# Scalar-and-vector graph message passing with tensor-product node update and normalisation

A Trainium2 kernel in raw Bass, and a series of changes to it. Each change is traced through the code, then its result is given.

The kernel first sorts edge records by the 128-node block of `src` into a DRAM table, then gathers `x` rows for the records and sums edge features per 128-node block into `sums` with one-hot matmuls. It then runs NU node blocks through a software pipeline. For each block the tensor engine turns the sums, forms the messages and fills PSUM banks with products (`product_s` in banks 0 and 1, `product_u` in banks 2 and 3). The scalar engine copies, scales and takes square roots, gpsimd adds pairs and builds the gram, and the vector engine reduces and normalises each block into `xall`, which is then stored. Buffers such as `rr`, `xs_low` and `agg` come in pairs chosen by block parity, and hand-written semaphore counts order every engine, including vector instructions that reuse a buffer of an earlier vector instruction.

## The inputs

The reference program's inputs, by name, type and shape:

~~~text
x: float32 [6250, 160]
src: int32 [206250]
dst: int32 [206250]
edge_attr_4: float32 [206250, 4]
node_vec1: float32 [6250, 1]
L0_gnn_Wm_ss: float32 [64, 64]
L0_gnn_Wm_vv: float32 [32, 64]
L0_gnn_Wm_sv: float32 [64, 32]
L0_gnn_Wm_vs: float32 [32, 32]
L0_gnn_Lm_s: float32 [64, 64]
L0_gnn_Lm_v: float32 [32, 32]
L0_gnn_Wu_ss: float32 [64, 64, 64]
L0_gnn_Wu_vv: float32 [32, 32, 64]
L0_gnn_Wu_sv: float32 [64, 32, 32]
L0_gnn_Wu_vs: float32 [32, 64, 32]
L0_gnn_Lu_s: float32 [64, 64]
L0_gnn_Lu_v: float32 [32, 32]
~~~

## The kernel

This version passes the check below.

~~~python
from contextlib import ExitStack
import concourse.bass as bass
from concourse import mybir
P = 128
LANE = 4
HALF = LANE // 2
SUPER = P * HALF
SHIFT = SUPER.bit_length() - 1
BITS = P.bit_length() - 1
STEP = 13
FIRST_STEPS = (5, 12)
CHUNK_STEPS = 27
REC = 6
RING = 4
S, V = 64, 32
D = S + 3 * V
SR, VR = 2 * D, 2 * D + 3 * S
SUMS = VR + V
SUMS_A = SUMS // 2
BANK = 512
ZSS, ZU = S * S // BANK, V * V // BANK
PAIRS = ZSS // 2
SRING = URING = 2
PAIR_AT = (0, 1, 2, 1)
PRODS = 4
REGION = 17752
EPS = 1e-5
INV_SQRT3, INV8, INV_SQRT32 = 0.5773502691896258, 0.125, 0.17677669529663687
INV64, INV32, INV_SQRT2048 = 0.015625, 0.03125, 0.022097086912079608
ALU = mybir.AluOpType
ACT = mybir.ActivationFunctionType
F32, BF16 = mybir.dt.float32, mybir.dt.bfloat16
I32, U32, U16 = mybir.dt.int32, mybir.dt.uint32, mybir.dt.uint16
AX_X = mybir.AxisListType.X
ds = bass.ds
def spread(ap, axis, n):
    ap = ap.unsqueeze(axis)
    shape = list(ap.shape)
    shape[axis] = n
    return ap.to_broadcast(shape)
def gnn_kernel(nc, x, src, dst, attr, node_vec, Wm_ss, Wm_vv, Wm_sv, Wm_vs, Lm_s, Lm_v,
               Wu_ss, Wu_vv, Wu_sv, Wu_vs, Lu_s, Lu_v, out):
    N, E = x.shape[0], src.shape[0]
    NB = -(-N // P)
    NK = NB + 1 + (NB + 1) % 2
    NU = NB + NB % 2
    NTAIL = N - (NB - 1) * P
    STEPS = -(-(-(-E // P)) // STEP)
    STEPS += STEPS % 2
    COLS = STEPS * STEP
    CHUNK = CHUNK_STEPS * STEP
    chunks = []
    while not chunks or sum(chunks[-1]) < STEPS:
        at = sum(chunks[-1]) if chunks else 0
        n = FIRST_STEPS[len(chunks)] if len(chunks) < len(FIRST_STEPS) else CHUNK_STEPS
        chunks.append((at, min(n, STEPS - at)))
    FULL = E // COLS
    REST = E - FULL * COLS
    assert FULL == P - 1 and 0 < REST < COLS and NB < NU <= NK
    GROUPS = -(-(P * COLS // SUPER + NK) // (2 * RING)) * 2 * RING
    BATCHES = GROUPS // 2
    assert GROUPS % 2 == 0 and GROUPS // 2 <= BANK and NB <= BATCHES // RING
    SLOTS = GROUPS * SUPER
    table = nc.dram_tensor("edge_table", (SLOTS, REC), F32, kind="Internal").ap()
    batches_of_table = table.rearrange("(q h p j) w -> q p h (j w)", h=2, p=P, j=HALF)
    ctx = ExitStack()
    with ctx:
        def sb(name, shape, dt=F32):
            return ctx.enter_context(nc.sbuf_tensor(name, shape, dt))
        def sem(name):
            return ctx.enter_context(nc.semaphore(name))
        xall = sb("xall", [P, NU, D])
        sums = sb("sums", [P, NK, SUMS])
        residual = xall[:, NB, :]
        ident = sb("ident", [P, P])
        iota = sb("iota", [P, P])
        region = sb("region", [P, REGION])
        place = [0]
        def carve(shape, dt=F32):
            n = 1
            for d in shape:
                n *= d
            words = n if dt in (F32, I32, U32) else -(-n // 2)
            v = region[:, place[0]:place[0] + words]
            place[0] += -(-words // 8) * 8
            assert place[0] <= REGION, place[0]
            if dt is not F32:
                v = v.bitcast(dt)[:, 0:n]
            if len(shape) == 2:
                v = v.rearrange("p (a b) -> p a b", b=shape[1])
            if len(shape) == 3:
                v = v.rearrange("p (a b c) -> p a b c", b=shape[1], c=shape[2])
            return v
        group_bucket = region[:, REGION - GROUPS:REGION].bitcast(I32)
        row_i = carve([COLS], I32)
        col_i = carve([COLS], I32)
        attr_s = carve([COLS, 4])
        block_b = carve([COLS], BF16)
        slot = carve([COLS])
        ones_row = carve([CHUNK])
        same = [carve([CHUNK], U16) for _ in range(2)]
        scan = [carve([CHUNK]) for _ in range(2)]
        junk = [slot.bitcast(BF16)[:, h * COLS:(h + 1) * COLS] for h in range(2)]
        FILL = SLOTS // P // 16
        assert FILL * 16 * P == SLOTS
        W0 = FIRST_STEPS[0] * STEP
        in_sums = sums[:, :, :].rearrange("p b c -> p (b c)")
        first_same, first_keep, first_scan = [in_sums[:, n * NK * (W0 + 1):(n + 1) * NK * (W0 + 1)] for n in range(3)]
        raw_u1 = xall[:, :, :].rearrange("p b d -> p (b d)")[:, 0:V * V]
        empty = carve([FILL, REC])
        bucket_no = carve([NK])
        count = carve([NK])
        total_i = carve([NK], I32)
        groups_f = carve([NK])
        first_group = carve([NK])
        before = carve([NK])
        ones_mat = carve([P])
        lower = carve([P])
        first_col = carve([1])
        group_no = carve([GROUPS])
        started = carve([GROUPS])
        stage_rec = [carve([STEP, REC]) for _ in range(2)]
        stage_slot = [carve([STEP], I32) for _ in range(2)]
        assert place[0] <= REGION - GROUPS, place[0]
        place[0] = 0
        rec = [carve([LANE, REC]) for _ in range(RING)]
        feat = [carve([LANE, SUMS]) for _ in range(RING)]
        hot = [carve([LANE, P]) for _ in range(RING)]
        vprod = [carve([LANE, 3 * V]) for _ in range(RING)]
        WEIGHTS = S * S // 2 + V * V + V * V // P * S + 4 * D + 3 * V
        AT_WEIGHTS = REGION - GROUPS - WEIGHTS
        assert place[0] <= AT_WEIGHTS, place[0]
        place[0] = AT_WEIGHTS
        w_ss = carve([S * S // 2])
        w_u1 = carve([V * V])
        w_vv = carve([V * V // P, S])
        w_lm = carve([D])
        w_wm = carve([D])
        w_sv01 = carve([3 * V])
        w_sv2 = carve([D])
        w_lin = carve([D])
        assert place[0] == REGION - GROUPS
        flip = carve([6 * P])
        stats = carve([6])
        moments = carve([2])
        std = carve([1])
        rstd = carve([1])
        place[0] = 0
        blk_sum = carve([SUMS])
        blk_x = [carve([D]) for _ in range(2)]
        xs_low = [carve([P]) for _ in range(2)]
        xs_high = [carve([P]) for _ in range(2)]
        xv_t = [carve([P]) for _ in range(2)]
        agg = [carve([D]) for _ in range(2)]
        a0_t = [carve([P]) for _ in range(2)]
        gram = carve([V * V])
        gram_t = [carve([BANK]) for _ in range(2)]
        gtmp = carve([V * V])
        rr = [carve([D]) for _ in range(2)]
        prod_ss = [carve([BANK]) for _ in range(PRODS)]
        pair = [carve([BANK]) for _ in range(3)]
        prod_u = carve([3 * (BANK // V) * 2 * V])
        assert place[0] <= AT_WEIGHTS, place[0]
        psum = ctx.enter_context(nc.psum_tensor("psum", [P, 8, BANK], F32))
        s_passed = sem("wait_passed")
        s_pad = sem("edge_pads_cleared")
        s_edges = sem("edges_loaded")
        s_attr = sem("attributes_loaded")
        s_x = sem("x_loaded")
        s_const = sem("constants_ready")
        s_empty = sem("empty_records_ready")
        s_table = sem("table_cleared")
        s_v = sem("vector_chain")
        s_count = sem("edges_counted")
        s_prefix = sem("prefixes_ready")
        s_start = sem("group_starts_ready")
        s_startT = sem("group_starts_turned")
        s_began = sem("started_ready")
        s_gb = sem("group_buckets_summed")
        s_slots = sem("slots_ready")
        s_scan = sem("scan_chain")
        s_staged = sem("records_staged")
        s_scattered = [sem(f"records_scattered{h}") for h in range(2)]
        s_first = sem("first_piece_chain")
        s_sums0 = sem("sums_cleared")
        s_rec = [sem(f"records_loaded{r}") for r in range(RING)]
        s_xg = [sem(f"x_gathered{r}") for r in range(RING)]
        s_xd = sem("x_times_dist_ready")
        s_vp = sem("v_products_ready")
        s_xr = sem("edge_features_ready")
        s_grp = sem("group_summed")
        s_added = sem("groups_added")
        s_w = sem("weights_cleared")
        s_raw = sem("raw_weight_loaded")
        s_turned = sem("raw_weight_reordered")
        s_wload = sem("weights_loaded")
        s_wready = sem("weights_ready")
        s_blk = sem("block_staged")
        s_t = sem("block_turned")
        s_tt = sem("turned_block_copied")
        s_ag = sem("messages_summed")
        s_agc = sem("messages_copied")
        s_a0 = sem("a0_turned")
        s_a0c = sem("a0_turned_copied")
        s_zs = sem("u0_bank_ready")
        s_sfree = sem("u0_banks_used")
        s_zu = sem("u1_bank_ready")
        s_ufree = sem("u1_banks_used")
        s_pair = sem("u0_pairs_added")
        s_tree = sem("u0_tree_chain")
        s_red = sem("products_reduced")
        s_g = sem("gram_chain")
        s_gt = sem("gram_turned")
        s_gtc = sem("gram_turned_copied")
        s_u = sem("update_summed")
        s_main = sem("block_products_done")
        s_y = sem("norm_chain")
        s_var = sem("variance_ready")
        s_std = sem("deviation_ready")
        s_done = sem("block_done")
        s_store = sem("stored")
        CONSTS = 11
        block = ctx.enter_context(nc.Block())
        def weight_loads():
            for h in range(2):
                yield (w_ss[h * S:h * S + S, :].rearrange("p (z k) -> p z k", k=BANK),
                       Wu_ss.rearrange("u v w -> u (v w)").rearrange("u (z h k) -> u z h k", h=2, k=BANK)[:, :, h, :])
            yield w_vv, Wu_vv.rearrange("u v w -> (u v) w").rearrange("(c p) w -> p c w", p=P)
            yield w_lm[0:S, 0:S], Lm_s
            yield w_wm[0:S, 0:S], Wm_ss
            for i in range(2):
                yield w_sv01[S * i:S * i + S, V * i:V * i + V], Wm_sv
            yield w_sv2[0:S, S + 2 * V:D], Wm_sv
            yield w_sv2[S:S + V, 0:S], Wm_vv
            yield w_lin[0:S, 0:S], Lu_s
            for i in range(3):
                c = slice(S + V * i, S + V * i + V)
                yield w_lm[i:3 * V:3, c], Lm_v
                yield w_wm[i:3 * V:3, c], Wm_vs
                yield w_lin[i:3 * V:3, c], Lu_v
        WLOADS = len(list(weight_loads()))
        @block.sync
        def _(sp):
            sp.sem_inc(s_count, 2)
            for s in (s_scan, s_gt, s_gtc, s_main, s_done):
                sp.sem_inc(s, 1)
            sp.wait_ge(s_pad, 1)
            for tile_, dram in ((row_i, src), (col_i, dst)):
                sp.dma_start(tile_[0:FULL, :], dram[0:FULL * COLS].rearrange("(p t) -> p t", t=COLS)).then_inc(s_edges, 16)
                sp.dma_start(tile_[FULL:P, 0:REST], dram[FULL * COLS:E].rearrange("(p t) -> p t", p=1)).then_inc(s_edges, 16)
            sp.dma_start(attr_s[0:FULL, :, :], attr[0:FULL * COLS, :].rearrange("(p t) w -> p t w", t=COLS)).then_inc(s_attr, 16)
            sp.dma_start(attr_s[FULL:P, 0:REST, :], attr[FULL * COLS:E, :].rearrange("(p t) w -> p t w", p=1)).then_inc(s_attr, 16)
            sp.wait_ge(s_empty, 3)
            rows = SLOTS // P
            flat = table.rearrange("(p r) w -> p r w", r=rows)
            for c in range(rows // FILL):
                sp.dma_start(flat[:, c * FILL:(c + 1) * FILL, :], empty).then_inc(s_table, 16)
            with nc.allow_non_contiguous_dma(reason="small weights"):
                sp.dma_start(raw_u1[0:S, :], Wu_sv.rearrange("u v w -> u (v w)")).then_inc(s_raw, 16)
                sp.dma_start(raw_u1[S:P, :].rearrange("p (u w) -> p u w", w=V), Wu_vs.rearrange("u v w -> v u w")).then_inc(s_raw, 16)
            for h in range(2):
                sp.wait_ge(s_scattered[h], 16 * STEP * (STEPS // 2))
            def load_records(i):
                for r in range(RING):
                    if type(i) is not int:
                        sp.wait_ge(s_grp, (i - 1) * 2 * RING + 2 * r + 2)
                    sp.dma_start(rec[r].rearrange("p (h j) w -> p h (j w)", h=2),
                                 batches_of_table[ds(i * RING + r, 1)].rearrange("q p h f -> (q p) h f")).then_inc(s_rec[r], 16)
            load_records(0)
            sp.wait_ge(s_w, 1)
            with nc.allow_non_contiguous_dma(reason="small weights"):
                for to, frm in weight_loads():
                    sp.dma_start(to, frm).then_inc(s_wload, 16)
            sp.wait_ge(s_turned, 1)
            sp.wait_ge(s_const, CONSTS)
            sp.dma_start(xall[0:NTAIL, NB - 1, :], x[(NB - 1) * P:N, :]).then_inc(s_x, 16)
            with sp.Fori(1, NB) as i:
                load_records(i)
                sp.dma_start(xall[:, ds(i - 1, 1), :].rearrange("p o d -> p (o d)"), x[ds((i - 1) * P, P), :]).then_inc(s_x, 16)
            with sp.Fori(NB, BATCHES // RING) as i:
                load_records(i)
            pairs = NU // 2
            with sp.Fori(0, pairs - 1) as i:
                sp.wait_ge(s_done, 2 * i + 3)
                sp.dma_start(out[ds(i * 2 * P, 2 * P), :].rearrange("(b p) d -> p b d", p=P),
                             xall[:, ds(i * 2, 2), :]).then_inc(s_store, 16)
            sp.wait_ge(s_done, NU + 1)
            stores = pairs - 1
            for b in range(NU - 2, NB):
                n = min(P, N - b * P)
                sp.dma_start(out[b * P:b * P + n, :], xall[0:n, b, :]).then_inc(s_store, 16)
                stores += 1
            sp.wait_ge(s_store, 16 * stores)
        @block.gpsimd
        def _(pool):
            g = nc.gpsimd
            g.iota(iota[:, :], [[1, P]], base=0, channel_multiplier=0, allow_small_or_imprecise_dtypes=True).then_inc(s_const, 1)
            g.iota(bucket_no, [[1, NK]], base=0, channel_multiplier=0, allow_small_or_imprecise_dtypes=True).then_inc(s_const, 1)
            g.iota(group_no, [[1, GROUPS]], base=0, channel_multiplier=0, allow_small_or_imprecise_dtypes=True).then_inc(s_const, 1)
            g.memset(ones_mat, 1.0).then_inc(s_const, 1)
            g.memset(ones_row, 1.0).then_inc(s_const, 1)
            pool.wait_ge(s_const, 5)
            g.affine_select(out=lower, in_=ones_mat, pattern=[[1, P]], compare_op=ALU.is_gt, fill=0.0,
                            base=0, channel_multiplier=-1).then_inc(s_const, 1)
            g.affine_select(out=ident[:, :], in_=ones_mat, pattern=[[1, P]], compare_op=ALU.is_equal, fill=0.0,
                            base=0, channel_multiplier=-1).then_inc(s_const, 1)
            g.memset(xall[:, NB - 1, :], 0.0).then_inc(s_const, 1)
            g.memset(residual[:, :], 2.0).then_inc(s_const, 1)
            pool.wait_ge(s_const, 9)
            g.affine_select(out=residual[:, 0:S], in_=residual[:, 0:S], pattern=[[-1, S]], compare_op=ALU.is_equal, fill=0.0,
                            base=0, channel_multiplier=1).then_inc(s_const, 1)
            residual_v = residual[:, S:D].rearrange("p (i w) -> p i w", i=3)
            g.affine_select(out=residual_v, in_=residual_v, pattern=[[-1, 3], [-3, V]], compare_op=ALU.is_equal, fill=0.0,
                            base=0, channel_multiplier=1).then_inc(s_const, 1)
            pool.wait_ge(s_table, 16 * (SLOTS // P // FILL))
            with pool.Fori(0, STEPS // 2) as i:
                for h in range(2):
                    pool.wait_ge(s_staged, i * 2 + h + 1)
                    pool.sem_inc(s_passed, 1)
                    for j in range(STEP):
                        g.indirect_dma_start(
                            out=table, out_offset=bass.IndirectOffsetOnAxis(ap=stage_slot[h][:, j:j + 1].bitcast(U32), axis=0),
                            in_=stage_rec[h][:, j, :], in_offset=None).then_inc(s_scattered[h], 16)
            with pool.Fori(0, BATCHES // RING) as i:
                for r in range(RING):
                    pool.wait_ge(s_rec[r], i * 16 + 16)
                    pool.sem_inc(s_passed, 1)
                    for j in range(LANE):
                        g.indirect_dma_start(
                            out=feat[r][:, j, 0:D], out_offset=None, in_=x,
                            in_offset=bass.IndirectOffsetOnAxis(ap=rec[r][:, j, 4:5].bitcast(U32), axis=0)).then_inc(s_xg[r], 16)
            with pool.Fori(0, NU // 2) as i:
                for p in range(2):
                    xv = blk_x[p][:, S:D].rearrange("p (u i) -> p u i", i=3)
                    a1 = agg[p][:, S:D].rearrange("p (i v) -> p i v", i=3)
                    b = i * 2 + p
                    def add_pair(k):
                        if k == 0:
                            pool.wait_ge(s_tree, b * 4 + 4)
                        if k == 3:
                            pool.wait_ge(s_tree, b * 4 + 5)
                        pool.wait_ge(s_sfree, b * ZSS + 2 * k + 2 + SRING)
                        g.tensor_tensor(pair[PAIR_AT[k]], prod_ss[2 * k % PRODS], prod_ss[2 * k % PRODS + 1], ALU.add).then_inc(s_pair, 1)
                    gm, gt = gram.rearrange("p (u v) -> p u v", v=V), gtmp.rearrange("p (u v) -> p u v", v=V)
                    pool.wait_ge(s_agc, b + 1)
                    pool.wait_ge(s_gt, b * 2 + 1)
                    for c in range(3):
                        if c == 2:
                            add_pair(1)
                            pool.wait_ge(s_g, b * 5 + 3)
                        g.tensor_tensor(gt if c else gm, spread(xv[:, :, c], 2, V), spread(a1[:, c, :], 1, V), ALU.mult).then_inc(s_g, 1)
                        if c:
                            if c == 2:
                                pool.wait_ge(s_pair, b * PAIRS + 2 + PRODS // 2)
                                g.tensor_tensor(pair[0], pair[0], pair[1], ALU.add).then_inc(s_tree, 1)
                            add_pair(2 * c - 2)
                            pool.wait_ge(s_g, b * 5 + 2 * c)
                            g.tensor_tensor(gm, gm, gt, ALU.add).then_inc(s_g, 1)
                    add_pair(3)
        @block.scalar
        def _(act):
            a = nc.scalar
            act.wait_ge(s_attr, 32)
            act.wait_ge(s_edges, 64)
            def stage(i):
                for h in range(2):
                    cols = ds(i * 2 * STEP + h * STEP, STEP)
                    act.wait_ge(s_slots, i * 2 + h + 1)
                    if type(i) is not int:
                        act.wait_ge(s_scattered[h], i * 16 * STEP)
                    a.activation(stage_rec[h][:, :, 0:4], attr_s[:, cols, :], ACT.Copy)
                    a.activation(stage_rec[h][:, :, 4].bitcast(I32), col_i[:, cols], ACT.Copy)
                    a.activation(stage_rec[h][:, :, 5], row_i[:, cols], ACT.Copy)
                    a.activation(stage_slot[h], slot[:, cols], ACT.Copy).then_inc(s_staged, 1)
            stage(0)
            with act.Fori(1, STEPS // 2) as i:
                stage(i)
            act.wait_ge(s_raw, 32)
            act.wait_ge(s_w, 1)
            a.activation(w_u1.rearrange("p (w v) -> p w v", v=V), raw_u1.rearrange("p (v w) -> p w v", w=V), ACT.Copy,
                         scale=INV_SQRT2048).then_inc(s_turned, 1)
            def times_dist(i):
                for r in range(RING):
                    act.wait_ge(s_xg[r], i * 16 * LANE + 16 * LANE)
                    for j in range(LANE):
                        last = a.activation(feat[r][:, j, D:2 * D], feat[r][:, j, 0:D], ACT.Copy, scale=rec[r][:, j, 3:4])
                    last.then_inc(s_xd, 1)
            with act.Fori(0, BATCHES // RING // 2) as i:
                times_dist(i)
            act.wait_ge(s_wload, 16 * WLOADS)
            a.activation(w_ss, w_ss, ACT.Copy, scale=INV64)
            a.activation(w_vv, w_vv, ACT.Copy, scale=INV_SQRT3 * INV32)
            a.activation(w_sv01, w_sv01, ACT.Copy, scale=INV8)
            a.activation(w_sv2[0:S, :], w_sv2[0:S, :], ACT.Copy, scale=INV8)
            a.activation(w_sv2[S:S + V, :], w_sv2[S:S + V, :], ACT.Copy, scale=INV_SQRT3 * INV_SQRT32)
            for w in (w_lm, w_wm, w_lin):
                a.activation(w[0:S, 0:S], w[0:S, 0:S], ACT.Copy, scale=INV8)
                last = a.activation(w[0:3 * V, S:D], w[0:3 * V, S:D], ACT.Copy, scale=INV_SQRT32)
            last.then_inc(s_wready, 1)
            with act.Fori(BATCHES // RING // 2, BATCHES // RING) as i:
                times_dist(i)
            act.wait_ge(s_added, GROUPS + 2 * RING)
            act.wait_ge(s_x, 16 * NB)
            for h in range(2):
                for z in (xs_low[h][S:P, :], xs_high[h][0:S, :], a0_t[h][0:S, :]):
                    a.activation(z, ident[0:S, :], ACT.Copy, scale=0.0)
            def multiply(b, p, *banks):
                for n in banks:
                    act.wait_ge(s_pair, b * PAIRS + n // 2 + 1)
                    act.wait_ge(s_zs, b * ZSS + n + 1)
                    for k in range(BANK // S):
                        at = n * (BANK // S) + k
                        last = a.activation(prod_ss[n % PRODS][:, k * S:(k + 1) * S], psum[:, n % SRING, k * S:(k + 1) * S], ACT.Copy,
                                            scale=agg[p][:, at:at + 1])
                    last.then_inc(s_sfree, 1)
            def stage_block(b, p):
                if not (type(b) is int and b == 0):
                    act.wait_ge(s_t, b)
                a.activation(blk_sum, sums[:, ds(b, 1), :].rearrange("p o c -> p (o c)"), ACT.Copy)
                if not (type(b) is int and b == 0):
                    act.wait_ge(s_main, b)
                a.activation(blk_x[p], xall[:, ds(b, 1), :].rearrange("p o c -> p (o c)"), ACT.Copy).then_inc(s_blk, 1)
            def copy_turned(b, p):
                act.wait_ge(s_t, b + 1)
                a.activation(xs_low[p][0:S, :], psum[0:S, 5, 3 * P:BANK], ACT.Copy)
                a.activation(xs_high[p][S:P, :], psum[0:S, 5, 3 * P:BANK], ACT.Copy)
                a.activation(flip[:, 0:P], psum[:, 5, 2 * P:3 * P], ACT.Copy)
                a.activation(flip[0:S, P:3 * P], psum[0:S, 5, 0:2 * P], ACT.Copy)
                a.activation(flip[0:3 * V, 3 * P:6 * P], psum[0:3 * V, 4, 0:3 * P], ACT.Copy)
                a.activation(xv_t[p][0:3 * V, :], psum[0:3 * V, 4, 3 * P:BANK], ACT.Copy).then_inc(s_tt, 1)
            def copy_messages(b, p):
                act.wait_ge(s_ag, b + 1)
                if not (type(b) is int and b == 0):
                    act.wait_ge(s_sfree, (b - 1) * ZSS + SRING)
                a.activation(agg[p], psum[:, 6, 0:D], ACT.Copy).then_inc(s_agc, 1)
            def copy_a0(b, p):
                act.wait_ge(s_a0, b + 1)
                a.activation(a0_t[p][S:P, :], psum[0:S, 6, D:D + P], ACT.Copy).then_inc(s_a0c, 1)
            def gram_copies(b):
                for h in range(2):
                    act.wait_ge(s_gt, b * 2 + h + 2)
                    a.activation(gram_t[h], psum[:, 4 + h, :], ACT.Copy).then_inc(s_gtc, 1)
            def deviation(b):
                act.wait_ge(s_var, b + 1)
                a.activation(std, moments[:, 1:2], ACT.Sqrt).then_inc(s_std, 1)
            def block_(b, p, before=True, after=True):
                act.wait_ge(s_agc, b + 1)
                multiply(b, p, 0, 1)
                if before:
                    gram_copies(b - 1)
                multiply(b, p, 2)
                if after:
                    stage_block(b + 1, 1 - p)
                multiply(b, p, 3, 4)
                if after:
                    copy_turned(b + 1, 1 - p)
                multiply(b, p, 5)
                if after:
                    copy_messages(b + 1, 1 - p)
                if before:
                    deviation(b - 1)
                multiply(b, p, 6)
                if after:
                    copy_a0(b + 1, 1 - p)
                multiply(b, p, 7)
            stage_block(0, 0)
            copy_turned(0, 0)
            copy_messages(0, 0)
            copy_a0(0, 0)
            block_(0, 0, False)
            block_(1, 1)
            with act.Fori(1, NU // 2 - 1) as i:
                block_(i * 2, 0)
                block_(i * 2 + 1, 1)
            block_(NU - 2, 0)
            block_(NU - 1, 1, after=False)
            gram_copies(NU - 1)
            deviation(NU - 1)
        @block.vector
        def _(dve):
            v = nc.vector
            for t, w in ((row_i, NB * P), (col_i, 0)):
                last = v.memset(t[:, REST:COLS], w)
            v.memset(attr_s[:, REST:COLS, :], 0.0).then_inc(s_pad, 1)
            v.memset(empty, 0.0).then_inc(s_empty, 1)
            dve.wait_ge(s_empty, 1)
            v.memset(empty[:, :, 5], -1.0).then_inc(s_empty, 2)
            dve.wait_ge(s_edges, 64)
            v.tensor_scalar(slot.bitcast(I32), row_i, BITS, None, ALU.arith_shift_right).then_inc(s_v, 1)
            dve.wait_ge(s_v, 1)
            v.tensor_copy(block_b, slot.bitcast(I32)).then_inc(s_v, 1)
            v.tensor_scalar(row_i, row_i, P - 1, None, ALU.bitwise_and).then_inc(s_v, 1)
            dve.wait_ge(s_v, 3)
            dve.wait_ge(s_const, CONSTS)
            with dve.Fori(0, NK // 2) as k:
                for h in range(2):
                    dve.wait_ge(s_count, 2 * k + h + 1)
                    v.tensor_scalar(junk[h], block_b, bucket_no[:, ds(2 * k + h, 1)], 0.0, ALU.is_equal, ALU.add,
                                    accum_out=count[:, ds(2 * k + h, 1)]).then_inc(s_count, 1)
            dve.wait_ge(s_prefix, 1)
            v.tensor_copy(total_i, psum[:, 0, 0:NK]).then_inc(s_v, 1)
            dve.wait_ge(s_v, 4)
            v.tensor_scalar(total_i, total_i, SUPER - 1, None, ALU.add).then_inc(s_v, 1)
            dve.wait_ge(s_v, 5)
            v.tensor_scalar(total_i, total_i, SHIFT, None, ALU.arith_shift_right).then_inc(s_v, 1)
            dve.wait_ge(s_v, 6)
            v.tensor_copy(groups_f, total_i).then_inc(s_v, 1)
            dve.wait_ge(s_v, 7)
            v.tensor_tensor_scan(first_group, ones_mat[:, 0:NK], groups_f, 0.0, ALU.mult, ALU.add).then_inc(s_v, 1)
            dve.wait_ge(s_v, 8)
            v.tensor_tensor(first_group, first_group, groups_f, ALU.subtract).then_inc(s_start, 1)
            dve.wait_ge(s_start, 1)
            v.tensor_scalar(before, psum[:, 0, NK:2 * NK], -1.0, None, ALU.add).then_inc(s_v, 1)
            dve.wait_ge(s_v, 9)
            v.scalar_tensor_tensor(out=before, in0=first_group, scalar=float(SUPER), in1=before,
                                   op0=ALU.mult, op1=ALU.add).then_inc(s_v, 1)
            dve.wait_ge(s_startT, 1)
            v.tensor_copy(first_col[0:NK, :], psum[0:NK, 1, 0:1]).then_inc(s_v, 1)
            dve.wait_ge(s_v, 11)
            v.tensor_scalar(started[0:NK, :], group_no[0:NK, :], first_col[0:NK, 0:1], None, ALU.is_ge).then_inc(s_began, 1)
            dve.wait_ge(s_gb, 1)
            v.tensor_scalar(group_bucket.rearrange("p (h q) -> p h q", h=2), psum[:, 2:4, 0:GROUPS // 2], -1.0, None, ALU.add).then_inc(s_v, 1)
            rows0 = [t.rearrange("p (k c) -> p k c", c=W0 + 1) for t in (first_same, first_keep, first_scan)]
            same0, keep0, scan0 = rows0
            v.memset(first_keep, 1.0).then_inc(s_first, 1)
            v.tensor_tensor(same0[:, :, 1:], spread(block_b[:, 0:W0], 1, NK), spread(bucket_no, 2, W0), ALU.is_equal)
            dve.wait_ge(s_v, 10)
            v.tensor_copy(same0[:, :, 0], before)
            dve.wait_ge(s_first, 1)
            v.memset(keep0[:, :, 0], 0.0).then_inc(s_first, 1)
            dve.wait_ge(s_first, 2)
            v.tensor_tensor_scan(first_scan, first_keep, first_same, 0.0, ALU.mult, ALU.add).then_inc(s_first, 1)
            dve.wait_ge(s_first, 3)
            v.tensor_copy(before, scan0[:, :, W0])
            v.tensor_tensor(same0[:, :, 1:], same0[:, :, 1:], scan0[:, :, 1:], ALU.mult).then_inc(s_first, 1)
            dve.wait_ge(s_first, 4)
            v.tensor_reduce(slot[:, 0:W0], same0[:, :, 1:].rearrange("p k c -> p c k"), AX_X, ALU.add).then_inc(s_first, 1)
            dve.wait_ge(s_first, 5)
            v.engine_nop().then_inc(s_slots, FIRST_STEPS[0])
            for c, (step0, steps) in enumerate(chunks[1:]):
                width = steps * STEP
                cols = slice(step0 * STEP, step0 * STEP + width)
                with dve.Fori(0, NK // 2) as k:
                    n = k * 8 + c * 4 * NK + 1
                    dve.wait_ge(s_scan, n)
                    for h in range(2):
                        v.tensor_scalar(same[h][:, 0:width], block_b[:, cols], bucket_no[:, ds(k * 2 + h, 1)], None, ALU.is_equal).then_inc(s_scan, 1)
                    for h in range(2):
                        dve.wait_ge(s_scan, n + 1 + h)
                        v.tensor_tensor_scan(scan[h][:, 0:width], ones_row[:, 0:width], same[h][:, 0:width], before[:, ds(k * 2 + h, 1)], ALU.mult, ALU.add).then_inc(s_scan, 1)
                    for h in range(2):
                        dve.wait_ge(s_scan, n + 3 + 3 * h)
                        dve.sem_inc(s_passed, 1)
                        v.tensor_copy(before[:, ds(k * 2 + h, 1)], scan[h][:, width - 1:width]).then_inc(s_scan, 1)
                        v.copy_predicated(slot[:, cols], same[h][:, 0:width], scan[h][:, 0:width]).then_inc(s_scan, 1)
                dve.wait_ge(s_scan, (c + 1) * 4 * NK + 1)
                v.engine_nop().then_inc(s_slots, steps)
            v.memset(sums[:, :, :], 0.0).then_inc(s_sums0, 1)
            dve.wait_ge(s_sums0, 1)
            v.engine_nop().then_inc(s_added, 2 * RING)
            for h in range(2):
                dve.wait_ge(s_scattered[h], 16 * STEP * (STEPS // 2))
            for t in (w_lm, w_wm, w_sv01, w_sv2, w_lin):
                last = v.memset(t, 0.0)
            last.then_inc(s_w, 1)
            def batch(i, r, add=lambda h: None):
                x_dist, s_r, v_r = feat[r][:, :, 0:2 * D], feat[r][:, :, SR:VR], feat[r][:, :, VR:SUMS]
                dve.wait_ge(s_xg[r], i * 16 * LANE + 16 * LANE)
                v.tensor_tensor(vprod[r].rearrange("p j (u i) -> p j u i", i=3),
                                x_dist[:, :, S:D].rearrange("p j (u i) -> p j u i", i=3),
                                spread(rec[r][:, :, 0:3], 2, V), ALU.mult).then_inc(s_vp, 1)
                add(0)
                v.tensor_tensor(s_r.rearrange("p j (i u) -> p j i u", u=S), spread(x_dist[:, :, 0:S], 2, 3),
                                spread(rec[r][:, :, 0:3], 3, S), ALU.mult)
                v.tensor_tensor(hot[r], spread(iota[:, :], 1, LANE), spread(rec[r][:, :, 5], 2, P), ALU.is_equal)
                dve.wait_ge(s_vp, i * RING + r + 1)
                v.tensor_reduce(v_r, vprod[r].rearrange("p j (u i) -> p j u i", i=3), AX_X, ALU.add).then_inc(s_xr, 1)
                add(1)
            def add_group(q, r, h):
                bucket = dve.value_load(group_bucket[0:1, ds(2 * q + h, 1)], min_val=0, max_val=NK - 1)
                dve.wait_ge(s_grp, 2 * q + h + 1)
                dve.wait_ge(s_added, 2 * q + h + 2 * RING)
                to = sums[:, ds(bucket, 1), :].rearrange("p o (z c) -> p (o z) c", c=SUMS_A)
                bank = 4 * (r % 2) + 2 * h
                v.tensor_tensor(to, to, psum[:, bank:bank + 2, 0:SUMS_A], ALU.add).then_inc(s_added, 1)
            for r in range(RING):
                if r < 2:
                    batch(0, r)
                else:
                    batch(0, r, lambda h: add_group(r - 2, r - 2, h))
            with dve.Fori(1, BATCHES // RING) as i:
                for r in range(RING):
                    batch(i, r, lambda h: add_group(i * RING + r - 2, (r - 2) % RING, h))
            for q in (BATCHES - 2, BATCHES - 1):
                for h in range(2):
                    add_group(q, q % RING, h)
            dve.wait_ge(s_added, GROUPS + 2 * RING)
            v.engine_nop().then_inc(s_sfree, SRING)
            v.engine_nop().then_inc(s_ufree, URING)
            v.engine_nop().then_inc(s_pair, PRODS // 2)
            v.engine_nop().then_inc(s_tree, 4)
            dve.wait_ge(s_wready, 1)
            v.tensor_tensor(w_lin[0:3 * V, :], w_lin[0:3 * V, :], residual[0:3 * V, :], ALU.add).then_inc(s_wready, 1)
            def add_last_pairs(b):
                dve.wait_ge(s_pair, b * PAIRS + PAIRS + PRODS // 2)
                v.tensor_tensor(pair[2], pair[2], pair[1], ALU.add).then_inc(s_tree, 1)
            def add_halves(b):
                dve.wait_ge(s_tree, b * 4 + 6)
                v.tensor_tensor(pair[0], pair[0], pair[2], ALU.add).then_inc(s_tree, 1)
            def sum_u0(b, p):
                dve.wait_ge(s_tree, b * 4 + 7)
                v.tensor_reduce(rr[p][:, 0:S], pair[0].rearrange("p (v w) -> p w v", w=S), AX_X, ALU.add).then_inc(s_tree, 1)
            def add_terms(b, p):
                dve.wait_ge(s_tree, b * 4 + 8)
                dve.wait_ge(s_u, b + 1)
                v.tensor_tensor(rr[p], psum[:, 7, 0:D], rr[p], ALU.add).then_inc(s_y, 1)
            def norm_stats(b, p):
                dve.wait_ge(s_y, b * 4 + 1)
                v.bn_stats(stats, rr[p]).then_inc(s_y, 1)
            def norm_moments(b):
                dve.wait_ge(s_y, b * 4 + 2)
                dve.sem_inc(s_passed, 1)
                v.bn_aggr(moments, stats).then_inc(s_y, 1)
            def add_eps(b):
                dve.wait_ge(s_y, b * 4 + 3)
                v.tensor_scalar(moments[:, 1:2], moments[:, 1:2], EPS, None, ALU.add).then_inc(s_var, 1)
            def invert_deviation(b):
                dve.wait_ge(s_std, b + 1)
                v.reciprocal(rstd, std).then_inc(s_y, 1)
            def normalize(b, p):
                dve.wait_ge(s_y, b * 4 + 4)
                to = xall[:, ds(b, 1), :].rearrange("p o c -> p (o c)")
                v.tensor_scalar(to[:, 0:S], rr[p][:, 0:S], moments[:, 0:1], rstd, ALU.subtract, ALU.mult)
                v.tensor_scalar(to[:, S:D].rearrange("p (w i) -> p i w", i=3), rr[p][:, S:D].rearrange("p (i w) -> p i w", i=3),
                                moments[:, 0:1], rstd, ALU.subtract, ALU.mult).then_inc(s_done, 1)
            def multiply_u1(b, p, z):
                k = z % 2
                other = blk_x[p][:, S:D].rearrange("p (u i) -> p i u", i=3) if k else \
                    agg[p][:, S:D].rearrange("p (i v) -> p i v", i=3)
                to = prod_u.rearrange("p (i w k) -> p i w k", i=3, k=2 * V)[:, :, :, k * V:(k + 1) * V]
                dve.wait_ge(s_zu, b * 2 * ZU + z + 1)
                for i in range(3):
                    last = v.tensor_tensor(to[:, i], psum[:, 2 + z % URING, :].rearrange("p (w k) -> p w k", k=V),
                                           spread(other[:, i], 1, BANK // V), ALU.mult)
                last.then_inc(s_ufree, 1)
            def reduce_u1(b, p, n, signal):
                rr1 = rr[p][:, S:D].rearrange("p (i w) -> p i w", w=V)
                W1 = BANK // V
                dve.wait_ge(s_ufree, b * 2 * ZU + URING + 2 * n + 2)
                v.tensor_reduce(rr1[:, :, n * W1:(n + 1) * W1], prod_u.rearrange("p (i w k) -> p i w k", i=3, k=2 * V), AX_X,
                                ALU.add).then_inc(signal, 1)
            def block_(b, p, before=True, before2=True):
                c, cp = b - 1, 1 - p
                dve.wait_ge(s_agc, b + 1)
                dve.wait_ge(s_main, b + 1)
                multiply_u1(b, p, 0)
                if before2:
                    normalize(b - 2, p)
                if before:
                    add_last_pairs(c)
                multiply_u1(b, p, 1)
                if before:
                    add_halves(c)
                reduce_u1(b, p, 0, s_red)
                if before:
                    sum_u0(c, cp)
                dve.wait_ge(s_red, b + 1)
                multiply_u1(b, p, 2)
                if before:
                    add_terms(c, cp)
                multiply_u1(b, p, 3)
                if before:
                    norm_stats(c, cp)
                reduce_u1(b, p, 1, s_main)
                if before:
                    norm_moments(c)
                    add_eps(c)
                    invert_deviation(c)
            block_(0, 0, False, False)
            block_(1, 1, True, False)
            with dve.Fori(1, NU // 2) as i:
                block_(i * 2, 0)
                block_(i * 2 + 1, 1)
            normalize(NU - 2, 0)
            dve.wait_ge(s_main, NU + 1)
            add_last_pairs(NU - 1)
            add_halves(NU - 1)
            sum_u0(NU - 1, 1)
            add_terms(NU - 1, 1)
            norm_stats(NU - 1, 1)
            norm_moments(NU - 1)
            add_eps(NU - 1)
            invert_deviation(NU - 1)
            normalize(NU - 1, 1)
        @block.tensor
        def _(pe):
            t = nc.tensor
            pe.wait_ge(s_const, CONSTS)
            pe.wait_ge(s_count, NK + 2)
            t.matmul(psum[:, 0, 0:NK], ones_mat, count, start=True, stop=True)
            t.matmul(psum[:, 0, NK:2 * NK], lower, count, start=True, stop=True).then_inc(s_prefix, 1)
            pe.wait_ge(s_start, 1)
            t.transpose(psum[0:NK, 1, 0:P], first_group, ident[:, :]).then_inc(s_startT, 1)
            pe.wait_ge(s_began, 1)
            for h in range(2):
                last = t.matmul(psum[:, 2 + h, 0:GROUPS // 2], ones_mat[0:NK, :],
                                started[0:NK, h * GROUPS // 2:(h + 1) * GROUPS // 2], start=True, stop=True)
            last.then_inc(s_gb, 1)
            with pe.Fori(0, BATCHES // RING) as i:
                for r in range(RING):
                    q = i * RING + r
                    pe.wait_ge(s_xr, q + 1)
                    pe.wait_ge(s_xd, q + 1)
                    for h in range(2):
                        pe.wait_ge(s_added, 2 * q + h + 2 * RING - 3)
                        for z in range(2):
                            for j in range(HALF):
                                last = t.matmul(psum[:, 4 * (r % 2) + 2 * h + z, 0:SUMS_A], hot[r][:, h * HALF + j, :],
                                                feat[r][:, h * HALF + j, z * SUMS_A:(z + 1) * SUMS_A],
                                                start=(j == 0), stop=(j == HALF - 1), skip_group_check=True)
                        last.then_inc(s_grp, 1)
            pe.wait_ge(s_wready, 2)
            pe.wait_ge(s_added, GROUPS + 2 * RING)
            weight_of = [(w_sv01, S, D), (w_lm[:, 0:S], 0, S), (w_wm[:, 0:S], 0, S), (w_lm[:, S:D], S, D), (w_wm[:, S:D], S, D), (w_sv2, 0, D)]
            turned = [(P, 2 * D, 5, 2 * P, 0), (S, 0, 5, 0, P), (S, D, 5, P, 2 * P), (3 * V, S, 4, 0, 3 * P),
                      (3 * V, D + S, 4, P, 4 * P), (3 * V, 2 * D + 2 * S, 4, 2 * P, 5 * P)]
            def turn(b, p):
                pe.wait_ge(s_blk, b + 1)
                for rows, c, bank, to, _ in turned:
                    t.transpose(psum[0:rows, bank, to:to + P], blk_sum[:, c:c + rows], ident[:, :])
                t.transpose(psum[0:S, 5, 3 * P:4 * P], blk_x[p][:, 0:S], ident[:, :])
                t.transpose(psum[0:3 * V, 4, 3 * P:4 * P], blk_x[p][:, S:D], ident[:, :]).then_inc(s_t, 1)
            def messages(b, p):
                pe.wait_ge(s_tt, b + 1)
                for n, (rows, _, _, _, at) in enumerate(turned):
                    w, c0, c1 = weight_of[n]
                    last = t.matmul(psum[:, 6, c0:c1], flip[0:rows, at:at + P], w[0:rows, :],
                                    start=(n == 0), stop=(n == len(turned) - 1), skip_group_check=True)
                last.then_inc(s_ag, 1)
            def turn_a0(b, p):
                pe.wait_ge(s_const, CONSTS)
                pe.wait_ge(s_agc, b + 1)
                t.transpose(psum[0:S, 6, D:D + P], agg[p][:, 0:S], ident[:, :]).then_inc(s_a0, 1)
            def product_s(b, p, *banks):
                for n in banks:
                    pe.wait_ge(s_sfree, b * ZSS + n + 1)
                    t.matmul(psum[:, n % SRING, :], (xs_high if n % 2 else xs_low)[p], w_ss[:, n // 2 * BANK:(n // 2 + 1) * BANK],
                             start=True, stop=True).then_inc(s_zs, 1)
            def product_u(b, p, z):
                n, k = z // 2, z % 2
                if k:
                    pe.wait_ge(s_a0c, b + 1)
                pe.wait_ge(s_ufree, b * 2 * ZU + z + 1)
                t.matmul(psum[:, 2 + z % URING, :], (a0_t if k else xs_low)[p], w_u1[:, n * BANK:(n + 1) * BANK],
                         start=True, stop=True).then_inc(s_zu, 1)
            def turn_gram(b):
                pe.wait_ge(s_g, b * 5 + 5)
                for c in range(8):
                    last = t.transpose(psum[:, 4 + c // 4, c % 4 * P:c % 4 * P + P], gram[:, c * P:(c + 1) * P], ident[:, :])
                    if c % 4 == 3:
                        last.then_inc(s_gt, 1)
            def other_terms(b, p, first_block=False):
                if not first_block:
                    pe.wait_ge(s_y, (b - 1) * 4 + 1)
                pe.wait_ge(s_gtc, b * 2 + 3)
                to = psum[:, 7, 0:D]
                t.matmul(to[:, 0:S], xs_low[p][0:S, :], w_lin[0:S, 0:S], start=True, stop=False, skip_group_check=True)
                t.matmul(to[:, S:D], xv_t[p][0:3 * V, :], w_lin[0:3 * V, S:D], start=False, stop=False, skip_group_check=True)
                for c in range(8):
                    last = t.matmul(to[:, 0:S], gram_t[c // 4][:, c % 4 * P:c % 4 * P + P], w_vv[:, c, :],
                                    start=False, stop=(c == 7), skip_group_check=True)
                last.then_inc(s_u, 1)
            def block_(b, p, before=True, after=True, first_before=False):
                product_u(b, p, 0)
                product_s(b, p, 0)
                product_u(b, p, 1)
                product_s(b, p, 1)
                if before:
                    turn_gram(b - 1)
                product_s(b, p, 2, 3)
                if before:
                    other_terms(b - 1, 1 - p, first_before)
                product_s(b, p, 4)
                product_u(b, p, 2)
                if after:
                    turn(b + 1, 1 - p)
                product_u(b, p, 3)
                product_s(b, p, 5)
                if after:
                    messages(b + 1, 1 - p)
                product_s(b, p, 6)
                if after:
                    turn_a0(b + 1, 1 - p)
                product_s(b, p, 7)
            turn(0, 0)
            messages(0, 0)
            turn_a0(0, 0)
            block_(0, 0, False)
            block_(1, 1, first_before=True)
            with pe.Fori(1, NU // 2 - 1) as i:
                block_(i * 2, 0)
                block_(i * 2 + 1, 1)
            block_(NU - 2, 0)
            block_(NU - 1, 1, after=False)
            turn_gram(NU - 1)
            other_terms(NU - 1, 1)
_INS = ['x', 'src', 'dst', 'edge_attr_4', 'node_vec1', 'L0_gnn_Wm_ss', 'L0_gnn_Wm_vv', 'L0_gnn_Wm_sv', 'L0_gnn_Wm_vs',
        'L0_gnn_Lm_s', 'L0_gnn_Lm_v', 'L0_gnn_Wu_ss', 'L0_gnn_Wu_vv', 'L0_gnn_Wu_sv', 'L0_gnn_Wu_vs', 'L0_gnn_Lu_s',
        'L0_gnn_Lu_v']
def kernel(**inputs):
    import numpy as _np
    import concourse.bacc as _bacc
    from concourse import mybir as _mybir
    from concourse.bass_utils import run_bass_kernel_spmd as _run
    nc = _bacc.Bacc("TRN2", target_bir_lowering=False, num_devices=1)
    arrays, args = {}, []
    for name in _INS:
        a = _np.ascontiguousarray(inputs[name])
        arrays[f"in_{name}_dram"] = a
        args.append(nc.dram_tensor(f"in_{name}_dram", a.shape, _mybir.dt.from_np(a.dtype), kind="ExternalInput").ap())
    out = nc.dram_tensor("out_0_dram", inputs['x'].shape, _mybir.dt.float32, kind="ExternalOutput").ap()
    gnn_kernel(nc, *args, out)
    r = _run(nc, [arrays], core_ids=[0])
    return r.results[0]["out_0_dram"]
~~~

## The check

Each version is built for the chip and then run in the instruction-level simulator with its race detector on. The run must end, and the outputs must be finite and agree with the reference within bounds. A version can fail by a data race (a PSUM bank conflict among them), a semaphore race, a deadlock, NaN or inf, wrong values, a read of memory that it has not written, or a refusal by the build. The simulator fills memory that was never written with NaN and refuses most reads of bytes that still belong to an earlier tile.

## Change 1, to the kernel above

~~~diff
--- before.py
+++ after.py
@@ -443,9 +443,12 @@
             def deviation(b):
                 act.wait_ge(s_var, b + 1)
                 a.activation(std, moments[:, 1:2], ACT.Sqrt).then_inc(s_std, 1)
-            def block_(b, p, before=True, after=True):
+            def block_(b, p, before=True, before2=True, after=True):
                 act.wait_ge(s_agc, b + 1)
-                multiply(b, p, 0, 1)
+                multiply(b, p, 0)
+                if before2:
+                    deviation(b - 2)
+                multiply(b, p, 1)
                 if before:
                     gram_copies(b - 1)
                 multiply(b, p, 2)
@@ -457,8 +460,6 @@
                 multiply(b, p, 5)
                 if after:
                     copy_messages(b + 1, 1 - p)
-                if before:
-                    deviation(b - 1)
                 multiply(b, p, 6)
                 if after:
                     copy_a0(b + 1, 1 - p)
@@ -467,14 +468,15 @@
             copy_turned(0, 0)
             copy_messages(0, 0)
             copy_a0(0, 0)
-            block_(0, 0, False)
-            block_(1, 1)
+            block_(0, 0, False, False)
+            block_(1, 1, True, False)
             with act.Fori(1, NU // 2 - 1) as i:
                 block_(i * 2, 0)
                 block_(i * 2 + 1, 1)
             block_(NU - 2, 0)
             block_(NU - 1, 1, after=False)
             gram_copies(NU - 1)
+            deviation(NU - 2)
             deviation(NU - 1)
         @block.vector
         def _(dve):
@@ -654,11 +656,13 @@
                 dve.wait_ge(s_agc, b + 1)
                 dve.wait_ge(s_main, b + 1)
                 multiply_u1(b, p, 0)
+                if before:
+                    add_last_pairs(c)
+                if before2:
+                    invert_deviation(b - 2)
+                multiply_u1(b, p, 1)
                 if before2:
                     normalize(b - 2, p)
-                if before:
-                    add_last_pairs(c)
-                multiply_u1(b, p, 1)
                 if before:
                     add_halves(c)
                 reduce_u1(b, p, 0, s_red)
@@ -675,12 +679,12 @@
                 if before:
                     norm_moments(c)
                     add_eps(c)
-                    invert_deviation(c)
             block_(0, 0, False, False)
             block_(1, 1, True, False)
             with dve.Fori(1, NU // 2) as i:
                 block_(i * 2, 0)
                 block_(i * 2 + 1, 1)
+            invert_deviation(NU - 2)
             normalize(NU - 2, 0)
             dve.wait_ge(s_main, NU + 1)
             add_last_pairs(NU - 1)
@@ -771,7 +775,6 @@
                                     start=False, stop=(c == 7), skip_group_check=True)
                 last.then_inc(s_u, 1)
             def block_(b, p, before=True, after=True, first_before=False):
-                product_u(b, p, 0)
                 product_s(b, p, 0)
                 product_u(b, p, 1)
                 product_s(b, p, 1)
@@ -791,10 +794,12 @@
                 product_s(b, p, 6)
                 if after:
                     turn_a0(b + 1, 1 - p)
+                    product_u(b + 1, 1 - p, 0)
                 product_s(b, p, 7)
             turn(0, 0)
             messages(0, 0)
             turn_a0(0, 0)
+            product_u(0, 0, 0)
             block_(0, 0, False)
             block_(1, 1, first_before=True)
             with pe.Fori(1, NU // 2 - 1) as i:
~~~

This change takes the Sqrt and reciprocal for block b-2 in block b, moves normalize(b - 2, p) after the second multiply_u1, and issues the first product_u of each block in the block before. Two things are to be checked: whether xs_low and the bank behind s_zu are ready for the earlier product_u, and whether normalize has finished reading rr[p] before reduce_u1(b, p, 0, s_red) overwrites it.

`product_u(b + 1, 1 - p, 0)` stands behind `messages(b + 1, 1 - p)`, whose wait on `s_tt` needs the last of the six copies of `copy_turned`; `xs_low` is the first of the six. Its `s_ufree` threshold is 4(b+1)+1 = 4b+5: `URING` 2, 4b from earlier blocks and three `multiply_u1` of block b. The third, z = 2, is the last reader of bank 2 in block b, so operand and bank are ready.

The second `tensor_scalar` of `normalize(b - 2, p)` reads `rr[p][:, S:D]`, and `reduce_u1(b, p, 0, s_red)` writes half of those columns. Take b = 2. The reduction waits for `s_ufree` 8+2+2 = 12: 2 initial, 8 from blocks 0 and 1, then `multiply_u1(2, 0, 0)` and `multiply_u1(2, 0, 1)`. Both are issued before `normalize(0, 0)`.

Between them `add_halves(1)` waits for `s_tree` 10, made of 4 initial, 4 of block 0, the gpsimd addition and `add_last_pairs(1)`, none of which follows `normalize`. `normalize` signals `s_done`, which the vector engine never awaits. Issue order is not a wait, so `rr[0]` is overwritten unordered with its reader: a data race.

Verdict: it fails with a data race.

Result: the version failed with a data race.

~~~text
RaceCondition: Single-core race (core 0)
WRITE(region) without proper synchronization with prior op READ(region) which is DVE instruction #3708, but this WRITE is only synchronized with DVE instructions through #3706.
Prior Instruction I-2445 : DVE TensorScalarPtr out=[dt.float32@xall_set:R[DVE_tmp_2443][[8000, 128], [1, 3], [3, 32]]] in=[dt.float32@region_set+5344:[[17752, 128], [1, 96]], dt.float32@region_set+17672:[[17752, 128], [1, 1]], dt.float32@region_set+17688:[[17752, 128], [1, 1]]] op0=AluOpType.subtract reverse0=False op1=AluOpType.mult reverse1=False apply_transpose=False is_tensor_scalar_addr=False is_scalar_tensor_tensor=False is_tensor_tensor_scan=False negate_second_output=False  update:S[block_done]++1
[cut]
~~~

## Change 2, to the kernel above

~~~diff
--- before.py
+++ after.py
@@ -443,9 +443,12 @@
             def deviation(b):
                 act.wait_ge(s_var, b + 1)
                 a.activation(std, moments[:, 1:2], ACT.Sqrt).then_inc(s_std, 1)
-            def block_(b, p, before=True, after=True):
+            def block_(b, p, before=True, before2=True, after=True):
                 act.wait_ge(s_agc, b + 1)
-                multiply(b, p, 0, 1)
+                multiply(b, p, 0)
+                if before2:
+                    deviation(b - 2)
+                multiply(b, p, 1)
                 if before:
                     gram_copies(b - 1)
                 multiply(b, p, 2)
@@ -457,8 +460,6 @@
                 multiply(b, p, 5)
                 if after:
                     copy_messages(b + 1, 1 - p)
-                if before:
-                    deviation(b - 1)
                 multiply(b, p, 6)
                 if after:
                     copy_a0(b + 1, 1 - p)
@@ -467,14 +468,15 @@
             copy_turned(0, 0)
             copy_messages(0, 0)
             copy_a0(0, 0)
-            block_(0, 0, False)
-            block_(1, 1)
+            block_(0, 0, False, False)
+            block_(1, 1, True, False)
             with act.Fori(1, NU // 2 - 1) as i:
                 block_(i * 2, 0)
                 block_(i * 2 + 1, 1)
             block_(NU - 2, 0)
             block_(NU - 1, 1, after=False)
             gram_copies(NU - 1)
+            deviation(NU - 2)
             deviation(NU - 1)
         @block.vector
         def _(dve):
@@ -654,13 +656,17 @@
                 dve.wait_ge(s_agc, b + 1)
                 dve.wait_ge(s_main, b + 1)
                 multiply_u1(b, p, 0)
+                if before:
+                    add_last_pairs(c)
+                if before2:
+                    invert_deviation(b - 2)
+                multiply_u1(b, p, 1)
                 if before2:
                     normalize(b - 2, p)
                 if before:
-                    add_last_pairs(c)
-                multiply_u1(b, p, 1)
-                if before:
                     add_halves(c)
+                if before2:
+                    dve.wait_ge(s_done, b)
                 reduce_u1(b, p, 0, s_red)
                 if before:
                     sum_u0(c, cp)
@@ -675,12 +681,12 @@
                 if before:
                     norm_moments(c)
                     add_eps(c)
-                    invert_deviation(c)
             block_(0, 0, False, False)
             block_(1, 1, True, False)
             with dve.Fori(1, NU // 2) as i:
                 block_(i * 2, 0)
                 block_(i * 2 + 1, 1)
+            invert_deviation(NU - 2)
             normalize(NU - 2, 0)
             dve.wait_ge(s_main, NU + 1)
             add_last_pairs(NU - 1)
@@ -771,7 +777,6 @@
                                     start=False, stop=(c == 7), skip_group_check=True)
                 last.then_inc(s_u, 1)
             def block_(b, p, before=True, after=True, first_before=False):
-                product_u(b, p, 0)
                 product_s(b, p, 0)
                 product_u(b, p, 1)
                 product_s(b, p, 1)
@@ -791,10 +796,12 @@
                 product_s(b, p, 6)
                 if after:
                     turn_a0(b + 1, 1 - p)
+                    product_u(b + 1, 1 - p, 0)
                 product_s(b, p, 7)
             turn(0, 0)
             messages(0, 0)
             turn_a0(0, 0)
+            product_u(0, 0, 0)
             block_(0, 0, False)
             block_(1, 1, first_before=True)
             with pe.Fori(1, NU // 2 - 1) as i:
~~~

This change takes the Sqrt and reciprocal for block b-2 in block b, moves normalize(b - 2, p) with an s_done wait before reduce_u1, and issues each block's first product_u one block earlier. Two things are to be checked: whether s_done reaching b means normalize has finished with rr[p], and whether the earlier product_u finds xs_low written and its bank released through s_ufree.

`sp.sem_inc(s, 1)` starts `s_done` at 1, and only the second `tensor_scalar` of `normalize` adds to it. Blocks 0 to b-2 give 1 + (b-1) = b, so block 2 waits for 2, made by `normalize(0, 0)`. That instruction is the reader of `rr[p][:, S:D]`, and `dve.wait_ge(s_done, b)` stands right before the reduction. The Trainium skill's PSUM page says engine-attached updates fire on completion, so the read is over. `normalize` is reached: in scalar block b, `deviation(b - 2)` follows only the `s_agc` wait and `multiply(b, p, 0)`, and the tail adds NU-2 and NU-1, giving NU square roots for NU reciprocals.

`messages(b + 1, 1 - p)` waits for `s_tt` b+2, set by the sixth copy of `copy_turned`, on a strictly FIFO engine; `xs_low` is the first copy. The earlier `product_u` follows it and waits for `s_ufree` 4b+5 = 2 + 4b + 3, so `multiply_u1(b, p, 2)`, the last reader of bank 2, is done. That multiply needs `product_u(b, p, 2)` and, through the reciprocal, `product_s(b, p, 0)`, both issued earlier on the tensor engine. Parking there holds back only `product_s(b, p, 7)` and later work.

Verdict: it passes the check.

Result: the version passed the check.

## Change 3, on top of change 2

~~~diff
--- before.py
+++ after.py
@@ -157,6 +157,7 @@
         gram_t = [carve([BANK]) for _ in range(2)]
         gtmp = carve([V * V])
         rr = [carve([D]) for _ in range(2)]
+        y = [carve([D]) for _ in range(2)]
         prod_ss = [carve([BANK]) for _ in range(PRODS)]
         pair = [carve([BANK]) for _ in range(3)]
         prod_u = carve([3 * (BANK // V) * 2 * V])
@@ -445,15 +446,14 @@
                 a.activation(std, moments[:, 1:2], ACT.Sqrt).then_inc(s_std, 1)
             def block_(b, p, before=True, before2=True, after=True):
                 act.wait_ge(s_agc, b + 1)
-                multiply(b, p, 0)
-                if before2:
-                    deviation(b - 2)
-                multiply(b, p, 1)
+                multiply(b, p, 0, 1)
                 if before:
                     gram_copies(b - 1)
                 multiply(b, p, 2)
                 if after:
                     stage_block(b + 1, 1 - p)
+                if before2:
+                    deviation(b - 2)
                 multiply(b, p, 3, 4)
                 if after:
                     copy_turned(b + 1, 1 - p)
@@ -464,6 +464,7 @@
                 if after:
                     copy_a0(b + 1, 1 - p)
                 multiply(b, p, 7)
+            a.activation(std, ident[:, 0:1], ACT.Sqrt)
             stage_block(0, 0)
             copy_turned(0, 0)
             copy_messages(0, 0)
@@ -612,13 +613,15 @@
             def sum_u0(b, p):
                 dve.wait_ge(s_tree, b * 4 + 7)
                 v.tensor_reduce(rr[p][:, 0:S], pair[0].rearrange("p (v w) -> p w v", w=S), AX_X, ALU.add).then_inc(s_tree, 1)
-            def add_terms(b, p):
+            def add_terms(b, p, first=False):
                 dve.wait_ge(s_tree, b * 4 + 8)
+                if not first:
+                    dve.wait_ge(s_done, b)
                 dve.wait_ge(s_u, b + 1)
-                v.tensor_tensor(rr[p], psum[:, 7, 0:D], rr[p], ALU.add).then_inc(s_y, 1)
+                v.tensor_tensor(y[p], psum[:, 7, 0:D], rr[p], ALU.add).then_inc(s_y, 1)
             def norm_stats(b, p):
                 dve.wait_ge(s_y, b * 4 + 1)
-                v.bn_stats(stats, rr[p]).then_inc(s_y, 1)
+                v.bn_stats(stats, y[p]).then_inc(s_y, 1)
             def norm_moments(b):
                 dve.wait_ge(s_y, b * 4 + 2)
                 dve.sem_inc(s_passed, 1)
@@ -632,8 +635,8 @@
             def normalize(b, p):
                 dve.wait_ge(s_y, b * 4 + 4)
                 to = xall[:, ds(b, 1), :].rearrange("p o c -> p (o c)")
-                v.tensor_scalar(to[:, 0:S], rr[p][:, 0:S], moments[:, 0:1], rstd, ALU.subtract, ALU.mult)
-                v.tensor_scalar(to[:, S:D].rearrange("p (w i) -> p i w", i=3), rr[p][:, S:D].rearrange("p (i w) -> p i w", i=3),
+                v.tensor_scalar(to[:, 0:S], y[p][:, 0:S], moments[:, 0:1], rstd, ALU.subtract, ALU.mult)
+                v.tensor_scalar(to[:, S:D].rearrange("p (w i) -> p i w", i=3), y[p][:, S:D].rearrange("p (i w) -> p i w", i=3),
                                 moments[:, 0:1], rstd, ALU.subtract, ALU.mult).then_inc(s_done, 1)
             def multiply_u1(b, p, z):
                 k = z % 2
@@ -656,36 +659,37 @@
                 dve.wait_ge(s_agc, b + 1)
                 dve.wait_ge(s_main, b + 1)
                 multiply_u1(b, p, 0)
+                if before2:
+                    norm_moments(b - 2)
+                multiply_u1(b, p, 1)
+                if before2:
+                    add_eps(b - 2)
                 if before:
                     add_last_pairs(c)
+                reduce_u1(b, p, 0, s_red)
+                if before:
+                    add_halves(c)
+                dve.wait_ge(s_red, b + 1)
+                multiply_u1(b, p, 2)
                 if before2:
                     invert_deviation(b - 2)
-                multiply_u1(b, p, 1)
+                if before:
+                    sum_u0(c, cp)
+                multiply_u1(b, p, 3)
                 if before2:
                     normalize(b - 2, p)
                 if before:
-                    add_halves(c)
-                if before2:
-                    dve.wait_ge(s_done, b)
-                reduce_u1(b, p, 0, s_red)
-                if before:
-                    sum_u0(c, cp)
-                dve.wait_ge(s_red, b + 1)
-                multiply_u1(b, p, 2)
-                if before:
-                    add_terms(c, cp)
-                multiply_u1(b, p, 3)
+                    add_terms(c, cp, not before2)
+                reduce_u1(b, p, 1, s_main)
                 if before:
                     norm_stats(c, cp)
-                reduce_u1(b, p, 1, s_main)
-                if before:
-                    norm_moments(c)
-                    add_eps(c)
             block_(0, 0, False, False)
             block_(1, 1, True, False)
             with dve.Fori(1, NU // 2) as i:
                 block_(i * 2, 0)
                 block_(i * 2 + 1, 1)
+            norm_moments(NU - 2)
+            add_eps(NU - 2)
             invert_deviation(NU - 2)
             normalize(NU - 2, 0)
             dve.wait_ge(s_main, NU + 1)
~~~

This change writes the result of add_terms to new buffers y, moves block b-2's moments, deviation and normalize to new points in block b, and moves the s_done wait into add_terms. Two things are to be checked: whether rr[p] and y[p] are each overwritten only after their last reader has finished, and whether deviation(b - 2) and add_eps(b - 2) can each be reached without a circular wait.

`add_terms(b - 2)` in block b-1 is now the last reader of `rr[p]`. It takes `s_y` to 4(b-2)+1, and `norm_stats(b - 2)` waits for that count before block b's reduction writes `rr[p]`. `y[cp]` is last read by `normalize(c - 2)`; `add_terms(c, cp)` waits for `s_done` c = 1 + (c-1). In block 3, c = 2 and the wait for 2 covers `normalize(0)`. `add_terms(0, 0, True)` skips the wait because `y[0]` has no earlier reader.

`add_eps(b - 2)` follows `multiply_u1(b, p, 1)`, whose product needs `s_a0c` b+1 from scalar block b-1 and `s_ufree` 4b+2 from vector block b-1. It needs nothing from scalar block b.

`deviation(b - 2)` stands after `stage_block(b + 1, 1 - p)`, which needs `s_main` b+1 from vector block b-1, and before `multiply(b, p, 3, 4)`. Product 4 needs `s_pair` 4b+3, so `add_pair(0)`, so `s_tree` 4b+4 from `sum_u0(b - 1)`, which stands behind `invert_deviation(b - 2)`. The square root precedes product 4, so that chain never closes. The tail supplies `deviation(NU - 2)` after `gram_copies(NU - 1)`, which, of the vector engine's work, needs only that up to block NU-1.

Verdict: it passes the check.

Result: the version passed the check.
